# A change to a kernel

A Trainium2 kernel in Tile. Each change is traced through the code before it is run; then its result is given, and at the end why.

## The inputs

From the reference program:

~~~python
kernel_name = 'mk_cond_resid_d1_seqx_r2_c37050'
_drawn_inputs = setup_inputs
def setup_inputs(seed: int=0):
    np.random.seed(seed)
    _w = jnp.asarray
    def _rec_inputs():
        import jax
        import jax.numpy as jnp
        _rk = jax.random.key(seed)
        x = 7.22e-05 + 1 * jax.random.normal(jax.random.fold_in(_rk, 1), (8, 512, 1024), jnp.float32)
        _lenS = 512 - jax.random.randint(jax.random.fold_in(_rk, 7), (8,), 0, max(1, 512 // 4) + 1, jnp.int32)
        _lenS2 = 512 - jax.random.randint(jax.random.fold_in(_rk, 8), (8,), 0, max(1, 512 // 4) + 1, jnp.int32)
        cond_2048 = jax.random.bernoulli(jax.random.fold_in(_rk, 11), 0.5063, (8, 1024)).astype(jnp.float32)
        return (x, cond_2048)
    x, cond_2048 = _rec_inputs()
    def _L0_cond_setup():
        import jax, jax.numpy as jnp
        import numpy as np
        NH = 8
        NEG = -1e+30
        key = jax.random.key(seed)
        k1, k2, k3, k4 = jax.random.split(key, 4)
        B, D, T = (4, 512, 1024)
        x = jax.random.normal(k1, (B, D, T), dtype=jnp.float32)
        mask = jax.random.randint(k2, (B, T), 0, 2).astype(jnp.float32)
        lim = float(np.sqrt(6.0 / (D + D)))
        Wq = jax.random.uniform(k3, (D, D), dtype=jnp.float32, minval=-lim, maxval=lim)
        Wo = jax.random.uniform(k4, (D, D), dtype=jnp.float32, minval=-lim, maxval=lim)
        return {'x': x, 'mask': mask, 'Wq': Wq, 'Wo': Wo}
    _L0_cond_all = _L0_cond_setup()
    _L0_cond_in = {k: v for k, v in _L0_cond_all.items() if k in ('Wq', 'Wo')}
    del _L0_cond_all
    return {'x': x, 'cond_2048': cond_2048, 'L0_cond_Wq': _L0_cond_in['Wq'], 'L0_cond_Wo': _L0_cond_in['Wo']}
def setup_inputs(seed=0):
    import zlib
    import numpy as np
    out = dict(_drawn_inputs(seed))
    spreads = {}
    factors = {}
    for name, (base, spread) in spreads.items():
        noise = np.random.default_rng([zlib.crc32(name.encode()), seed]).standard_normal(out[name].shape)
        drawn = base * np.exp(spread * noise) if base else spread * noise
        out[name] = jnp.asarray(drawn.astype(out[name].dtype))
    for name, factor in factors.items():
        out[name] = (out[name] * factor).astype(out[name].dtype)
    return out
~~~

## The kernel

This version passes the check below. Parts that the changes do not touch are left out, as marked.

~~~python
import math
from collections import defaultdict, deque
from contextlib import ExitStack
import concourse.bass as bass
import concourse.tile as tile
from concourse import mybir
from concourse.masks import make_identity
from concourse._compat import with_exitstack
F32 = mybir.dt.float32
I32 = mybir.dt.int32
AF = mybir.ActivationFunctionType
ALU = mybir.AluOpType
AX = mybir.AxisListType
PSUM = bass.MemoryType.PSUM
# ... lines 15 to 18 left out
Q = 32
SHORT = 536
LONG = 576
TINY = 1e-26
@with_exitstack
def attention_of_all_tokens(ctx, tc, x, mask, out, ident, wqT, woT):
    nc = tc.nc
    B, D, T = x.shape
    P = 128
    DK = D // NH
    SCALE = 1.0 / math.sqrt(DK)
    ND = D // P
    NT = T // P
    NB = 512
    NN = T // NB
    G = NB // P
    A = P // Q
    sb = ctx.enter_context(tc.tile_pool(name="gsb", bufs=2))
    ps = ctx.enter_context(tc.tile_pool(name="gps", bufs=2, space=PSUM))
    dr = ctx.enter_context(tc.tile_pool(name="gdr", bufs=2, space=DRAM))
# ... lines 39 to 41 left out
    def load_batch(b):
        xs[b] = []
        for c in range(ND):
            xt = sb.tile([P, T], F32, tag="x", name=f"x_{b}_{c}", bufs=ND)
# ... lines 46 to 63 left out
    def prep_tasks(b, pr):
        nm = f"{b}_{pr}"
        qT = sb.tile([P, T], F32, tag="qT", name=f"qT_{nm}", bufs=1)
        def project(n):
            cols = slice(n * NB, (n + 1) * NB)
            pq = bank(f"pq_{nm}_{n}")
# ... lines 70 to 89 left out
        def values():
# ... lines 91 to 99 left out
        if (b, pr) not in vds:
# ... lines 101 to 108 left out
    es, rs, sums, ris, tes, rbs, cTs, avs = {}, {}, {}, {}, {}, {}, {}, {}
    def scores(u):
        b, pr, h, c = u
        nm = "%d_%d_%d_%d" % u
# ... lines 113 to 136 left out
        b, pr, h, c = u
# ... lines 138 to 144 left out
        b, pr, h = head
        nm = "%d_%d_%d" % head
        ri = ris.pop(head)
        pt = bank(f"pr_{nm}")
# ... lines 149 to 151 left out
        row = dr.tile([NT, P], F32, tag="row", name=f"row_{nm}")
# ... lines 153 to 159 left out
    def attend(head, part):
        b, pr, h = head
        nm = "%d_%d_%d" % head
# ... lines 163 to 165 left out
        av = avs[head]
# ... lines 167 to 207 left out
    def output(b, ec, n):
        nm = f"{b}_{ec}_{n}"
# ... lines 210 to 212 left out
        po = bank(f"po_{nm}")
# ... lines 214 to 228 left out
    with tc.manual_schedule():
# ... lines 230 to 236 left out
        for i in range(len(heads) + 1):
            head = heads[i] if i < len(heads) else None
            before = heads[i - 1] if i else None
# ... lines 240 to 270 left out
def attention_of_kept_tokens(ctx, tc, x, mask, wq, wo, out, ident, wqT, woT, verdict, flag):
    nc = tc.nc
    B, D, T = x.shape
    P = 128
    DK = D // NH
    SCALE = 1.0 / math.sqrt(DK)
    ND = D // P
    NT = T // P
    NB = 512
    NN = T // NB
    A = P // Q
# ... lines 282 to 284 left out
    NC = -(-LONG // P)
    LAST = NC - 1
    LP = LAST * P
    W = NC * P
    QW = LP + DK
    E = NB // 2
    assert LP < SHORT < LONG == QW and DK == P // 2 and TA == NT * Q
    NK = KH = END = SH = SW = 0
    sizes, places = [], []
    heads = [slice(h * DK, (h + 1) * DK) for h in range(2)]
    def fit_to(n):
        nonlocal NK, KH, END, SH, SW
        NK, KH, END = n, n // 2, n - LP
        SH = Q if END <= Q else DK
        SW = SH * ND
        sizes[:] = [P] * LAST + [DK]
        places[:] = [slice(END + c * P, END + (c + 1) * P) for c in range(LAST)] + [slice(0, END)]
    sb = ctx.enter_context(tc.tile_pool(name="fsb", bufs=2))
    ps = ctx.enter_context(tc.tile_pool(name="fps", bufs=2, space=PSUM))
    dr = ctx.enter_context(tc.tile_pool(name="fdr", bufs=2, space=DRAM))
    keep = ctx.enter_context(tc.tile_pool(name="keep", bufs=1))
# ... lines 306 to 316 left out
    sums = [keep.tile([P, 2, NC], F32, name=f"sums_{i}") for i in range(2)]
# ... lines 318 to 322 left out
    rows_of_x = [dr.tile([T + 1, D], F32, name=f"xd_{b}", bufs=1) for b in range(B)]
    def banks(name, tag="t"):
        return ps.tile([P, 2, NB], F32, tag=tag, name=name, bufs=2 if tag == "s" else 1)
    def flip(to, block, r):
        nc.tensor.matmul(to, block, ident[heads[r], heads[r]], start=True, stop=True)
    behind = mybir.DependencyInfo(mybir.DependencyClass.Sync, mybir.DependencyReason.DATA)
    reads = {}
    def follow(mm, read):
        if read:
            tc.add_manual_dep(mm.ins, read, behind, reason="other row tiles' banks")
    weights = {}
    xs, xbars, xins, xcs, searches = {}, {}, {}, {}, {}
    stores = [[], []]
    def by_quarters(t):
        return t.rearrange("(k f) (a t) -> a f k t", k=K, a=A)
# ... lines 338 to 345 left out
    def load_piece(b, i, queue=None):
        half, a = divmod(i, A)
# ... lines 348 to 352 left out
        )
    def load_natural(b, r, to):
        features = x[b].rearrange("(d p) t -> d p t", d=ND)
# ... lines 356 to 370 stand in the diff
        nc.vector.transpose(
            xt.rearrange("p i (k f) -> p i k f", f=Q),
            in_blocks(xs[b], b)[:, i * n : (i + 1) * n],
        )
        def store():
            nc.sync.dma_start(by_tokens(rows_of_x[b][:T, :])[:, i * n : (i + 1) * n, :], xt)
        stores[1].append(store)
    def end_rows(b):
        nc.gpsimd.dma_start(rows_of_x[b][T : T + 1, :], seen["zero"])
    def add_features(b, i):
# ... lines 381 to 383 left out
        nc.vector.tensor_reduce(xbars[b][:, ks], xs[b][:, ks, :], axis=AX.X, op=ALU.add)
    def place_ranks(b):
        rank = sb.tile([P, T], F32, tag="rank", name=f"rank_{b}", bufs=1)
        found = sb.tile([P, NC], F32, tag="found", name=f"found_{b}")
        if b:
            source = sb.tile([P, NC], I32, tag="source", name=f"source_{b}")
        else:
            source = keep.tile([P, NC], I32, name="source_0")
# ... lines 392 to 398 left out
    def search(b, i):
        rank, found, source = searches[b]
# ... lines 401 to 403 left out
        nc.vector.tensor_scalar(
            junk[:, :n], rank[:, i * P :], key[:, col], 0.0, ALU.is_le, ALU.add, accum_out=found[:, col]
        )
        nc.vector.tensor_scalar(source[:, col], found[:, col], float(i * P), None, ALU.add)
    def gather(b, i):
# ... lines 409 to 411 left out
        xin = sb.tile([P, D], F32, tag="xin", name=f"xin_{b}_{i}", bufs=NC)
# ... lines 413 to 423 left out
    def collect(b, i, pt, at=256):
        n = sizes[i]
        xin, xc = xins[b][i], place_columns(b)
        for d in range(ND):
            for r in range(n // DK):
                for c in range(2):
                    flip(
                        pt[heads[c], r, at + d * DK : at + (d + 1) * DK],
                        xin[heads[r], d * P + c * DK : d * P + (c + 1) * DK],
                        r,
                    )
        def end(copy=nc.vector.tensor_copy):
            if i < LAST:
                copy(
                    xc[:, :, i * P : (i + 1) * P].rearrange("p d (r n) -> p r d n", r=2),
                    pt[:, :, at : at + E].rearrange("p r (d n) -> p r d n", d=ND),
                )
            else:
                copy(
                    xc[:, :, LP:NK],
                    pt[:, 0, at : at + E].rearrange("p (d n) -> p d n", d=ND)[:, :, :END],
                )
        return end
    def spread_mean(b):
        wide = sb.tile([P, T], F32, tag="junk", name=f"wide_{b}", bufs=1)
        nc.vector.tensor_tensor(
            wide[:, :D].rearrange("p (k f) -> p k f", f=Q),
# ... lines 451 to 455 left out
    def put_mean(b, pt, wide):
        xc = place_columns(b)
        at = 384
# ... lines 459 to 468 left out
        def end():
            half = sb.tile([P, ND], F32, tag="half", name=f"half_{b}")
            nc.vector.tensor_copy(half, pt[:, 0, at : at + ND])
            nc.vector.tensor_tensor(xc[:, :, NK], half, pt[:, 1, at : at + ND], ALU.add)
        return end
# ... lines 474 to 486 stand in the diff
            pqs[pair] = banks(f"pq_{b}_{pr}")
        pq = pqs[pair]
        for d in range(ND):
            for r in range(2):
                hf = r ^ sweep
                n = KH + hf
                for c in range(2):
                    mm = nc.tensor.matmul(
                        pq[heads[c], hf, :n],
                        wqT[heads[r], d, pr * P + c * DK : pr * P + (c + 1) * DK],
                        xcs[b][heads[r], d, hf * KH : hf * KH + n],
                        start=(sweep == 0 and d == 0),
                        stop=(sweep == 1 and d == ND - 1),
                    )
                    if sweep == 1 and d == r == c == 0:
# ... lines 502 to 514 stand in the diff
            for d in range(ND):
                nc.tensor.matmul(
                    pq[:, hf, :n],
                    wqT[:, d, pr * P : (pr + 1) * P],
                    xcs[b][:, d, hf * KH : hf * KH + n],
# ... lines 520 to 522 left out
            nc.scalar.copy(qT[:, hf * KH : (hf + 1) * KH], pq[:, hf, :KH])
        fill_queries(pair, pq)
    def turn_values(pair, pt):
        qT = qTs[pair]
        v = vs[pair] = sb.tile([P, NC, P], F32, tag="v", name="v_%d_%d" % pair, bufs=2)
        for i in range(LAST):
            for h in range(2):
                for c in range(2):
                    at = i * P + c * DK
                    flip(
# ... lines 533 to 542 stand in the diff
        for h in range(2):
            for c in range(2):
                flip(pt[heads[c], h, :DK], qT[heads[h], LP:QW], h)
        def end():
            copy = nc.vector.tensor_copy(
                v[:, LAST, :].rearrange("p (h d) -> p h d", h=2), pt[:, :, :DK]
            )
            reads["values"] = copy.ins.name
        return end
    squares = {}
    def square(pair):
        sq = squares[pair] = sb.tile([P, NC, P], F32, tag="sq", name="sq_%d_%d" % pair, bufs=1)
        nc.scalar.activation(sq[:, :LAST, :], vs[pair][:, :LAST, :], AF.Square)
    def top_of(pair):
        nm = "%d_%d" % pair
        sq, v = squares.pop(pair), vs[pair]
        nc.vector.tensor_tensor(sq[:, LAST, :], v[:, LAST, :], v[:, LAST, :], ALU.mult)
        lengths = sb.tile([P, 2 * NC], F32, tag="len", name=f"len_{nm}")
        nc.vector.tensor_reduce(
# ... lines 562 to 564 left out
            op=ALU.add,
# ... lines 566 to 569 left out
        b, pr = pair
        nm = f"{b}_{pr}"
# ... lines 572 to 583 left out
        b, pr = pair
        nm = f"{b}_{pr}"
# ... lines 586 to 591 left out
    def scores(pair, c):
        qT, nm = qTs[pair], "%d_%d_%d" % (*pair, c)
        acc = sums[pair[1] % 2]
        if c < LAST:
            e = sb.tile([P, 2, 2, KH], F32, tag="e", name=f"e_{nm}", bufs=4)
            s = [banks(f"s_{nm}_{h}", "s") for h in range(2)]
            for hf in range(2):
                for h in range(2):
                    for r in range(2):
                        to = slice(r * DK, (r + 1) * DK)
# ... lines 602 to 610 left out
        else:
            e = sb.tile([P, 2, KH], F32, tag="el", name=f"el_{nm}")
            s = banks(f"s_{nm}", "s")
            for h in range(2):
                for hf in range(2):
                    to = slice(hf * DK, (hf + 1) * DK)
# ... lines 617 to 636 left out
    def weigh(pair, c, cross, read=None):
        v, e = vs[pair], es[pair, c]
        first = (pair, c) not in begun
# ... lines 640 to 655 left out
    def weigh_behind(pair, before, c, read):
        cross = c in (2, 4)
        if c == 0:
            if before:
                weigh(before, LAST - 1, cross, read)
                weigh(before, LAST, cross)
        elif c == 1:
            weigh(pair, 0, cross)
        else:
            weigh(pair, c - 2, cross, read)
            weigh(pair, c - 1, cross)
# ... lines 667 to 671 left out
    def end_values(pair):
        copy = nc.scalar.copy(by_halves(place_contexts(pair)), avs.pop(pair)[:, :, :KH])
        reads["contexts"] = copy.ins.name
    def end_values_last(pair):
        cT, av = place_contexts(pair), avs.pop(pair)
# ... lines 677 to 682 left out
        pt = banks("rb_%d" % pair[1])
# ... lines 684 to 696 left out
        b, pr = pair
# ... lines 698 to 709 left out
        b, pr = pair
# ... lines 711 to 713 left out
        row = rows[pair] = dr.tile([2, NC, A, Q], F32, tag="row", name=f"row_{b}_{pr}")
# ... lines 715 to 719 left out
        row = rows.pop(pair)
# ... lines 721 to 727 left out
    def sum_last(pair):
        rb = rbs[pair]
        end = rb[:, LP : LP + DK]
# ... lines 731 to 744 left out
    def products(po, b, i, sweep, read=None):
        for pr in range(ND):
# ... lines 747 to 759 left out
        for pr in range(ND):
# ... lines 761 to 769 left out
    def place_result(b, i):
        return sb.tile([P, D], F32, tag="oc", name=f"oc_{b}_{i}", bufs=3)
    def store_result(b, i, oc, queue):
        od = place_outputs(b)
        if i < LAST:
            queue.dma_start(od[places[i], :], oc)
            return
        for j in range(P // SH):
            queue.dma_start(
                od[places[i], j * SW : (j + 1) * SW], oc[(j + 1) * SH - END : (j + 1) * SH, :SW]
            )
    def output(b, i, sweep, read=None):
        if sweep == 0:
            pos[b, i] = banks("po_%d_%d" % (b, i))
        products(pos[b, i], b, i, sweep, read)
        if sweep == 0:
            return
        oc = place_result(b, i)
        nc.scalar.copy(oc.rearrange("p (s e) -> p s e", s=2), pos.pop((b, i))[:, :, :E])
        store_result(b, i, oc, nc.gpsimd)
    def short_output(b, po, at):
        oc = place_result(b, LAST)
        half = sb.tile([P, E], F32, tag="short", name=f"short_{b}", bufs=1)
        nc.vector.tensor_copy(half[:, :SW], po[:, 0, at : at + SW])
        nc.vector.tensor_tensor(oc[:, :SW], half[:, :SW], po[:, 1, at : at + SW], ALU.add)
        store_result(b, LAST, oc, nc.gpsimd)
    partials = {}
    def whole_products(po, b, i, first, last):
        for pr in range(first, last):
            if i < LAST:
                at, n, w = i * P, P, D
            else:
                at, n, w = NK - SH, SH, SW
            for j in range(P // n):
                nc.tensor.matmul(
                    po[j * n : (j + 1) * n, :w],
                    cTs[b, pr][:, at : at + n],
                    woT[:, pr, j * w : (j + 1) * w],
                    start=(pr == first),
                    stop=(pr == last - 1),
                )
# ... lines 811 to 836 stand in the diff
        gs[b, i] = g
    def finish_blocks(b, i):
        if i == 0:
            wholes[b] = sb.tile([P, K, TA], F32, tag="x", name=f"whole_{b}", bufs=2)
        nc.vector.transpose(
            in_blocks(wholes[b], b)[:, i],
            gs.pop((b, i)).rearrange("p (k f) -> p k f", f=Q),
        )
    def store_whole(b, i, queue=None):
        half, a = divmod(i, A)
        ks = slice(half * K // 2, (half + 1) * K // 2)
        (queue or nc.sync).dma_start(
            by_quarters(out[b])[a][:, ks, :], wholes[b][a * Q : (a + 1) * Q, ks, :]
        )
    def fetch_last(b):
        for i in range(NT):
            tag, bufs = ("xin", NC) if i < NC else ("g", NT)
            g = sb.tile([P, D], F32, tag=tag, name=f"g_{b}_{i}", bufs=bufs)
            most = min(NK, END + (i + 1) * P)
# ... lines 856 to 862 left out
    def fetch(b, i):
        nc.gpsimd.indirect_dma_start(
# ... lines 865 to 868 left out
            compute_op=ALU.add,
        )
    residual = []
    def load_residual(r):
        t = sb.tile([P, ND, NK + 1], F32, tag="xc", name=f"residual_{r}", bufs=2)
        load_natural(B - 1, r, t[:, :, :NB])
        residual.append(t)
    def finish_tokens(b, i):
        r, at = divmod(i * P, NB)
        xr = residual[r][:, :, at : at + P]
        pt = banks(f"o_{b}_{i}", ("t", "av")[i % 2])
        o = pt[:, 0, :].rearrange("p (d t) -> p d t", d=ND)
# ... lines 881 to 887 stand in the diff
        for store in stores[1]:
            store()
        stores[1] = stores[0]
        stores[0] = []
    pairs = [(b, pr) for b in range(B) for pr in range(ND)]
    def load_weights(w, nm, queue=None):
        weights[nm] = []
        for e in range(ND):
# ... lines 896 to 908 stand in the diff
            for r in range(2):
                for c in range(2):
                    at = d * P + c * DK
                    flip(
                        pt[heads[c], r, e * DK : (e + 1) * DK],
                        weights["wo"][e][heads[r], at : at + DK],
                        r,
                    )
        nc.scalar.copy(
            woT[:, d, :].rearrange("p (e r m) -> p r e m", e=ND, r=2),
            pt[:, :, :E].rearrange("p r (e m) -> p r e m", e=ND),
        )
    def early():
        BC = B * NT
# ... lines 923 to 925 left out
        rowed = seen["rowed"] = keep.tile([BC, P], F32, name="rowed")
        x0 = sb.tile([P, ND, T], F32, tag="x", name="x_0", bufs=2)
        for r in range(NN):
# ... lines 929 to 935 stand in the diff
        load_weights(wq, "wq")
        make_identity(nc, ident)
        ones = keep.tile([P, P], F32, name="ones")
# ... lines 939 to 941 left out
        before = keep.tile([BC, B, NT], F32, name="before")
        same = keep.tile([BC, B], F32, name="same")
# ... lines 944 to 950 left out
        nc.gpsimd.tensor_copy(before, same.unsqueeze(2).to_broadcast([BC, B, NT]))
        where(before, before, [[NT, B], [1, NT]], ALU.is_gt, 0, -1)
        nc.gpsimd.iota(
            key, pattern=[[P, NC]], base=0, channel_multiplier=1, allow_small_or_imprecise_dtypes=True
# ... lines 955 to 957 left out
        nc.vector.tensor_reduce(
            within, ident.rearrange("p (a f) -> p f a", a=A), axis=AX.X, op=ALU.add
        )
        seen["zero"] = keep.tile([1, D], F32, name="zero")
# ... lines 962 to 967 left out
        nc.vector.tensor_reduce(totals[:, 0:1], mrow, axis=AX.X, op=ALU.add)
        nc.vector.tensor_tensor(odd, mrow, mrow, ALU.mult)
        nc.vector.tensor_tensor(odd, odd, mrow, ALU.not_equal)
        nc.vector.tensor_reduce(totals[:, 1:2], odd, axis=AX.X, op=ALU.add)
        nc.vector.tensor_copy(spread, totals.unsqueeze(2).to_broadcast([BC, 2, P]))
        pt = banks("mcol_t")
        pr = pt[:, 1, :]
        nc.tensor.transpose(pt[:, 0, :BC], mrow, ident[:BC, :BC])
        mcol = keep.tile([P, BC], F32, name="mcol")
        nc.scalar.copy(mcol, pt[:, 0, :BC])
        nc.tensor.matmul(pr[:BC, :P], mcol, upto, start=True, stop=False)
        nc.tensor.matmul(
            pr[:BC, :P], before.rearrange("p b c -> p (b c)"), spread[:, 0, :], start=False, stop=True
        )
        pk = banks("kept_t", "av")[:, 0, :]
        nc.tensor.matmul(pk[:, 0:B], spread[:, 0, :], same, start=True, stop=True)
        nc.tensor.matmul(pk[:, B : B + 1], spread[:, 1, :], ones[:BC, 0:1], start=True, stop=True)
        rank = keep.tile([BC, P], F32, name="rank_row")
        nc.scalar.copy(rank, pr[:BC, :P])
        seen["upto"], seen["before"] = upto, before
# ... lines 988 to 991 left out
        pt = banks("rank_t", "s")
        for i in range(NT):
            r, at = divmod(i, NT // NN)
            nc.tensor.matmul(
                pt[:, r, at * P : (at + 1) * P],
                ident[:BC, i : i + 1].to_broadcast([BC, P]),
                rank,
                start=True,
                stop=True,
# ... lines 1001 to 1010 stand in the diff
        nc.vector.tensor_scalar(verdict, most[:, 0:1], float(2 * T), None, ALU.min)
        nc.vector.memset(low, 1.0)
        nc.vector.memset(lowest, 1.0)
        nc.vector.memset(flag, 1)
        for i in range(NC):
# ... lines 1016 to 1022 left out
        )
        for b in (0, B - 1):
            nc.sync.dma_start(
                rowed[b * NT : (b + 1) * NT, :], mask[b].rearrange("(c p) -> c p", p=P)
# ... lines 1027 to 1036 stand in the diff
        nc.vector.tensor_scalar(
            blanks[:DK, :, LAST], kept[:DK, :], -1.0, float(KH), ALU.mult, ALU.add
        )
        nc.vector.tensor_scalar(blanks[:DK, :, LAST], blanks[:DK, :, LAST], 0.0, None, ALU.max)
        nc.vector.tensor_scalar(
            blanks[DK:P, :, LAST], kept[DK:P, :], -1.0, float(NK), ALU.mult, ALU.add
        )
        nc.vector.tensor_scalar(
            blanks[DK:P, :, LAST], blanks[DK:P, :, LAST], float(KH), None, ALU.min
        )
    def rank_rows():
        BC = B * NT
        rowed = seen["rowed"]
        total = sb.tile([BC, 1], F32, tag="total", name="row_totals", bufs=1)
        nc.vector.tensor_reduce(total, rowed, axis=AX.X, op=ALU.add)
        wide = sb.tile([BC, P], F32, tag="junk", name="row_spread", bufs=1)
        nc.vector.tensor_copy(wide, total.to_broadcast([BC, P]))
        pt = banks("row_t", "av")
        nc.tensor.transpose(pt[:, 0, :BC], rowed, ident[:BC, :BC])
        turned = sb.tile([P, BC], F32, tag="turned", name="row_turned", bufs=1)
        nc.vector.tensor_copy(turned, pt[:, 0, :BC])
        nc.tensor.matmul(pt[:BC, 1, :P], turned, seen["upto"], start=True, stop=False)
        nc.tensor.matmul(
            pt[:BC, 1, :P],
            seen["before"].rearrange("p b c -> p (b c)"),
# ... lines 1062 to 1065 left out
        rank = seen["rank"] = sb.tile([BC, P], F32, tag="rank_rows", name="rank_rows", bufs=1)
        nc.vector.tensor_copy(rank, pt[:BC, 1, :P])
        nc.sync.dma_start(ranks, rank)
    def place_all():
        mrow, rank = seen["rowed"], seen["rank"]
        home, wrap = homes
        nc.vector.tensor_scalar(home, rank, float(-NK), None, ALU.add)
        nc.vector.tensor_tensor(home, home, mrow, ALU.mult)
        nc.vector.tensor_scalar(home, home, float(NK - 1 + END), None, ALU.add)
        nc.vector.tensor_scalar(wrap, home, float(NK), float(-NK), ALU.is_ge, ALU.mult)
        nc.vector.tensor_tensor(home, home, wrap, ALU.add)
# ... lines 1077 to 1080 left out
            nc.sync.dma_start(placed[:, :B, :], places_of.rearrange("b (p i) -> p b i", i=NT))
            nc.sync.dma_start(placed[:, B, :], places_of[B - 1].rearrange("(c p) -> p c", p=P))
        seen["placed"] = placed
    def turn_places():
        nc.vector.tensor_copy(block_origin, seen["placed"][:, :B, :])
        nc.vector.tensor_copy(origin, seen["placed"][:, B, :])
    def plan():
        todo = defaultdict(list)
        def put(at, task, *args, rank=0):
            todo[at].append((rank, task, args))
        def middle(ahead, take):
            pt = banks("v_%d_%d" % ahead)
            ends = [turn_values(ahead, pt)]
            if take:
# ... lines 1095 to 1103 stand in the diff
            ends = [turn_last_values(ahead, pt)]
            if take:
                ends.append(collect(*take, pt, P))
            if mean:
                ends.append(put_mean(mean, pt, seen.pop(("wide", mean))))
            if short is not None:
                short_products(pt, short, P)
            for end in ends:
                end()
            if short is not None:
                short_output(short, pt, P)
            top_of(ahead)
# ... lines 1116 to 1119 left out
            seen["wide", b] = spread_mean(b)
        takes, lasts, means, shorts = {}, {}, {}, {}
        for n in range(1, B):
# ... lines 1123 to 1146 stand in the diff
                lasts[n - 1, 2], means[n - 1, 0] = (n, LAST), n
                put((m, 1, 4), load_ranks, n, rank=2)
            for i, at in enumerate(loads):
                put(at, load_piece, n, i, rank=1)
            for i, at in enumerate(turns):
                put(at, turn, n, i, rank=20)
            for i, at in enumerate(feats):
                put(at, add_features, n, i, rank=21)
            b, pr = [at for at in means if means[at] == n][0]
            put((b, pr, 3), widen, n, rank=19)
# ... lines 1157 to 1168 stand in the diff
            shorts[b + 2, 0] = b
        for p, (b, pr) in enumerate(pairs[:-1]):
            ahead = pairs[p + 1]
            if p:
                put((b, pr, 0), project, ahead, 0, rank=6)
# ... lines 1174 to 1180 stand in the diff
                begin_end,
                ahead,
                lasts.get((b, pr)),
                means.get((b, pr)),
                shorts.get((b, pr)),
                rank=-2,
            )
            put((b, pr, 4), end_end, ahead, rank=7)
        for b in range(B - 1):
            m = b + 2
# ... lines 1191 to 1226 stand in the diff
        put((last, 3, 2), begin_outputs, last, (0, LAST), rank=11)
        put((last, 3, 3), begin_outputs, last, (1, 2), rank=11)
        put((last, 3, 4), begin_outputs, last, (3,), rank=11)
        for d in range(ND):
            put((0, d // 2, 3 + d % 2), turn_outputs, d, rank=12)
        put((0, 1, 1), place_all, rank=1)
        put((0, 1, 3), load_places, rank=1)
        put((0, 2, 1), turn_places, rank=1)
        for b in range(2, B):
            put((0, 2, b % NC), end_rows, b, rank=2)
        return todo
    def late(n):
        fit_to(n)
        for d in (ods, pqs, pos, xcs, es, partials, reads):
# ... lines 1241 to 1243 left out
        for i in range(NC):
            gather(0, i)
        count_blanks()
        for i in range(2 * A):
# ... lines 1248 to 1252 left out
        nc.vector.tensor_scalar(xcs[0][:, :, NK], seen["xbar"], 1.0 / T, None, ALU.mult)
        for i in range(NC):
            pt = banks(f"xc_0_{i}", ("av", "t")[i % 2])
            collect(0, i, pt, 0)()
        project_first(pairs[0])
        pt = banks("v_0_0", "s")
        turn_values(pairs[0], pt)()
        square(pairs[0])
        pt = banks("x_0_0", "s")
# ... lines 1262 to 1268 left out
        for p, pair in enumerate(pairs):
            b, pr = pair
            before = pairs[p - 1] if p else None
            second = pairs[p - 2] if p > 1 else None
            final = p + 1 == len(pairs)
            for c in range(NC):
# ... lines 1275 to 1277 left out
                        if low <= rank < high:
                            task(*args)
                run(-9, 0)
# ... lines 1281 to 1289 stand in the diff
                        inv = inverses(before)
                    else:
                        invert(before)
# ... lines 1293 to 1298 stand in the diff
                    spread(before, inv)
                    contexts(before)
                run(10, 99)
                issue_stores()
        last = pairs[-1]
        weigh_behind(None, last, 0, "partials")
# ... lines 1305 to 1315 stand in the diff
        )
        nc.vector.tensor_reduce(worst[:, 1:2], lowest, axis=AX.X, op=ALU.min)
        nc.vector.tensor_tensor(worst[:, 0:1], worst[:, 0:1], worst[:, 1:2], ALU.min)
        pt = banks("worst_t", "av")
        nc.tensor.transpose(pt[:1, 0, :P], worst[:, 0:1], ident)
        one = sb.tile([1, 1], F32, tag="one", name="one")
# ... lines 1322 to 1329 stand in the diff
    return early, late
@with_exitstack
def turn_all_weights(ctx, tc, weights, ident):
    nc = tc.nc
    P, ND, D = weights[0][1].shape
    sb = ctx.enter_context(tc.tile_pool(name="wsb", bufs=2 * ND))
    ps = ctx.enter_context(tc.tile_pool(name="wps", bufs=2, space=PSUM))
    for k, (w, wT) in enumerate(weights):
        rows = []
        for e in range(ND):
            t = sb.tile([P, D], F32, tag="w", name=f"w_{k}_{e}")
            nc.sync.dma_start(t, w[e * P : (e + 1) * P, :])
            rows.append(t)
        for d in range(ND):
            pt = ps.tile([P, D], F32, tag="wt", name=f"wt_{k}_{d}")
            for e in range(ND):
                nc.tensor.transpose(
                    pt[:, e * P : (e + 1) * P], rows[e][:, d * P : (d + 1) * P], ident
                )
            nc.scalar.copy(wT[:, d, :], pt)
@with_exitstack
def kernel_body(
# ... lines 1352 to 1355 left out
    wq: bass.AP,
    wo: bass.AP,
    out: bass.AP,
):
    nc = tc.nc
    B, D, T = x.shape
    P = 128
    ND = D // P
    const = ctx.enter_context(tc.tile_pool(name="const", bufs=1))
    ident = const.tile([P, P], F32, name="ident")
    wqT = const.tile([P, ND, D], F32, name="wqT")
# ... lines 1367 to 1409 left out
~~~

## The check

Each version is built for the chip and then run in the instruction-level simulator with its race detector on. The run must end, and the outputs must be finite and agree with the reference within bounds. A version can fail by a data race, a semaphore race, a deadlock, NaN or inf, wrong values, a read of memory that it has not written, or a refusal by the build. The simulator fills memory that was never written with NaN and refuses most reads of bytes that still belong to an earlier tile. Tile gives a tile its slot at its first write; tiles of one tag take their slots in the order in which the code first writes them, while other ready work may be reordered; a deadlock over slots is found when the kernel is built.

## Change 1, to the kernel above

~~~diff
--- before.py
+++ after.py
@@ -356,15 +356,18 @@
         for d in range(ND):
             nc.sync.dma_start(to[:, d, :], features[d][:, r * NB : (r + 1) * NB])
     def turn_first(i, pt, x0):
-        r, at = divmod(i * P, NB)
-        for d in range(ND):
-            nc.tensor.transpose(
-                pt[:, i % 2, d * P : (d + 1) * P], x0[:, d, i * P : (i + 1) * P], ident
-            )
-        tag = "oc" if i < 3 else "xin"
-        xt = sb.tile([P, D], F32, tag=tag, name=f"xt_0_{i}", bufs=3 if i < 3 else NC)
-        nc.scalar.copy(xt, pt[:, i % 2, :])
-        nc.gpsimd.dma_start(rows_of_x[0][i * P : (i + 1) * P, :], xt)
+        for j in range(2):
+            for d in range(ND):
+                at = (i + j) * P
+                nc.tensor.transpose(
+                    pt[:, j, d * P : (d + 1) * P], x0[:, d, at : at + P], ident
+                )
+        for j in range(2):
+            k = i + j
+            tag = "oc" if k < 3 else "xin"
+            xt = sb.tile([P, D], F32, tag=tag, name=f"xt_0_{k}", bufs=3 if k < 3 else NC)
+            nc.scalar.copy(xt, pt[:, j, :])
+            nc.gpsimd.dma_start(rows_of_x[0][k * P : (k + 1) * P, :], xt)
     def turn(b, i):
         n = NT // NQ
         xt = sb.tile([P, n, D], F32, tag="xt", name=f"xt_{b}_{i}", bufs=2)
@@ -474,13 +477,13 @@
     qTs, qms, vs, tops, biases, shares, pqs = {}, {}, {}, {}, {}, {}, {}
     def place_queries(pair):
         nm = "%d_%d" % pair
-        qTs[pair] = sb.tile([P, QW], F32, tag="qT", name=f"qT_{nm}", bufs=2)
-        qms[pair] = sb.tile([P, 1], F32, tag="qm", name=f"qm_{nm}", bufs=4)
-        return qTs[pair], qms[pair]
+        qTs[pair] = sb.tile([P, QW + 1], F32, tag="qT", name=f"qT_{nm}", bufs=2)
+        return qTs[pair]
     def fill_queries(pair, pq):
-        if QW > NK:
-            nc.scalar.copy(qTs[pair][:, NK:QW], pq[:, 1, KH - (QW - NK) : KH])
-        nc.vector.tensor_copy(qms[pair], pq[:, 1, KH : KH + 1])
+        nc.scalar.copy(qTs[pair][:, NK : QW + 1], pq[:, 1, KH - (QW - NK) : KH + 1])
+    def keep_mean(pair):
+        qms[pair] = sb.tile([P, 1], F32, tag="qm", name="qm_%d_%d" % pair, bufs=4)
+        nc.vector.tensor_copy(qms[pair], qTs[pair][:, QW : QW + 1])
     def project(pair, sweep, read=None):
         b, pr = pair
         if sweep == 0:
@@ -502,13 +505,13 @@
                         follow(mm, reads[read])
         if sweep == 0:
             return
-        qT, qm = place_queries(pair)
+        qT = place_queries(pair)
         copy = nc.scalar.copy(qT[:, :NK].rearrange("p (s k) -> p s k", s=2), pq[:, :, :KH])
         reads["queries"] = copy.ins.name
         fill_queries(pair, pqs.pop(pair))
     def project_first(pair):
         b, pr = pair
-        qT, qm = place_queries(pair)
+        qT = place_queries(pair)
         for hf in range(2):
             pq = banks(f"pq_{b}_{pr}_{hf}", ("t", "av")[hf])
             n = KH + hf
@@ -533,10 +536,11 @@
                         pt[heads[c], h, i * DK : (i + 1) * DK], qT[heads[h], at : at + DK], h
                     )
         def end():
-            nc.vector.tensor_copy(
+            copy = nc.vector.tensor_copy(
                 v[:, :LAST, :].rearrange("p c (h d) -> p h c d", h=2),
                 pt[:, :, :E].rearrange("p h (c d) -> p h c d", c=LAST),
             )
+            reads["turned"] = copy.ins.name
         return end
     def turn_last_values(pair, pt):
         qT, v = qTs[pair], vs[pair]
@@ -811,26 +815,33 @@
     def whole_output(b, chunks):
         po = banks("po_%d_%d" % (b, chunks[0]))
         for j, i in enumerate(chunks):
+            whole_products(po[:, j, :], b, i, 0, ND)
+        for j, i in enumerate(chunks):
             n = D if i < LAST else SW
-            whole_products(po[:, j, :], b, i, 0, ND)
             oc = place_result(b, i)
             nc.scalar.copy(oc[:, :n], po[:, j, :n])
             store_result(b, i, oc, nc.gpsimd)
     def begin_outputs(b, chunks):
         po = banks("pa_%d_%d" % (b, chunks[0]))
         for j, i in enumerate(chunks):
+            whole_products(po[:, j, :], b, i, 0, ND - 1)
+        for j, i in enumerate(chunks):
             n = D if i < LAST else SW
-            whole_products(po[:, j, :], b, i, 0, ND - 1)
             pa = sb.tile([P, D], F32, tag="xin", name=f"pa_{b}_{i}", bufs=NC)
             copy = nc.scalar.copy(pa[:, :n], po[:, j, :n])
             reads["partials"] = copy.ins.name
             partials[i] = pa
-    def end_output(b, i, po):
-        n = D if i < LAST else SW
-        whole_products(po, b, i, ND - 1, ND)
-        oc = place_result(b, i)
-        nc.vector.tensor_tensor(oc[:, :n], po[:, :n], partials[i][:, :n], ALU.add)
-        store_result(b, i, oc, nc.sync)
+    def end_outputs(b, chunks, tag):
+        po = banks("po_%d_%d" % (b, chunks[0]), tag)
+        for j, i in enumerate(chunks):
+            whole_products(po[:, j, :], b, i, ND - 1, ND)
+        def end():
+            for j, i in enumerate(chunks):
+                n = D if i < LAST else SW
+                oc = place_result(b, i)
+                nc.vector.tensor_tensor(oc[:, :n], po[:, j, :n], partials[i][:, :n], ALU.add)
+                store_result(b, i, oc, nc.scalar)
+        return end
     def load_rows(b, i):
         g = sb.tile([P, D], F32, tag="g", name=f"g_{b}_{i}", bufs=NT)
         nc.sync.dma_start(g, by_tokens(rows_of_x[b][:T, :])[:, i, :])
@@ -881,7 +892,7 @@
         for d in range(ND):
             nc.tensor.transpose(o[:, d, :], gs[b, i][:, d * P : (d + 1) * P], ident)
         nc.vector.tensor_tensor(xr, o, xr, ALU.add)
-        nc.scalar.dma_start(
+        (nc.sync, nc.scalar)[i % 2].dma_start(
             out[b, :, i * P : (i + 1) * P].rearrange("(d p) t -> p d t", d=ND), xr
         )
     def issue_stores():
@@ -896,13 +907,14 @@
             t = sb.tile([P, D], F32, tag="g", name=f"{nm}_{e}", bufs=NT)
             (queue or nc.sync).dma_start(t, w[e * P : (e + 1) * P, :])
             weights[nm].append(t)
-    def turn_weights(nm, d, pt):
-        to = pt[:, d % 2, :]
-        for e in range(ND):
-            nc.tensor.transpose(
-                to[:, e * P : (e + 1) * P], weights[nm][e][:, d * P : (d + 1) * P], ident
-            )
-        nc.scalar.copy(wqT[:, d, :], to)
+    def turn_weights(pt, first):
+        for d in range(2):
+            for e in range(ND):
+                at = (first + d) * P
+                nc.tensor.transpose(
+                    pt[:, d, e * P : (e + 1) * P], weights["wq"][e][:, at : at + P], ident
+                )
+        nc.scalar.copy(wqT[:, first : first + 2, :], pt)
     def turn_outputs(d):
         pt = banks(f"wo_t{d}")
         for e in range(ND):
@@ -929,7 +941,7 @@
             load_natural(0, r, x0[:, :, r * NB : (r + 1) * NB])
         n = P // NT
         for h in range(2):
-            nc.gpsimd.dma_start(
+            nc.sync.dma_start(
                 given.rearrange("(g h) (i t) -> h g i t", h=2, t=n)[h],
                 mask.rearrange("b (a i h t) -> h (b a) i t", a=A, i=NT, h=2)[h],
             )
@@ -1001,10 +1013,8 @@
             )
         nc.scalar.copy(searches[0][0].rearrange("p (r n) -> p r n", r=NN), pt)
         pt = None
-        for i in range(NT):
-            if i % 2 == 0:
-                pt = banks(f"xt_0_{i}", ("s", "t", "av", "s")[i // 2])
-            turn_first(i, pt, x0)
+        for i in range(0, NT, 2):
+            turn_first(i, banks(f"xt_0_{i}", ("s", "t", "av", "s")[i // 2]), x0)
         nc.vector.tensor_scalar(key[DK:P, LAST:NC], key[DK:P, LAST:NC], float(-DK), None, ALU.add)
         nc.vector.tensor_reduce(most[:, 0:1], kept, axis=AX.X, op=ALU.max)
         nc.vector.tensor_tensor(most[:, 0:1], most[:, 0:1], most[:, 1:2], ALU.add)
@@ -1027,10 +1037,8 @@
             )
         xbar = seen["xbar"] = keep.tile([P, ND], F32, name="xbar_0")
         nc.vector.tensor_reduce(xbar, x0, axis=AX.X, op=ALU.add)
-        for d in range(ND):
-            if d % 2 == 0:
-                pt = banks(f"wq_t{d}", ("t", "av")[d // 2])
-            turn_weights("wq", d, pt)
+        for d in range(0, ND, 2):
+            turn_weights(banks(f"wq_t{d}", ("t", "av")[d // 2]), d)
     def count_blanks():
         for c in range(LAST):
             nc.vector.tensor_scalar(blanks[:, :, c], kept, -1.0, float(NK), ALU.mult, ALU.add)
@@ -1095,9 +1103,11 @@
                 ends.append(collect(*take, pt))
             for end in ends:
                 end()
-        def alone(take):
-            pt = banks("xc_%d_%d" % take)
-            collect(*take, pt)()
+        def alone(*taken):
+            pt = banks("xc_%d_%d" % taken[0])
+            ends = [collect(*take, pt, E * j) for j, take in enumerate(taken)]
+            for end in ends:
+                end()
         extra = {}
         def begin_end(ahead, take, mean, short):
             pt = extra[ahead] = banks("x_%d_%d" % ahead, "s")
@@ -1123,24 +1133,26 @@
             m = n - 2
             if n == 1:
                 loads = []
-                turns = [(0, 0, 1), (0, 0, 1), (0, 0, 2), (0, 0, 2)]
-                finds = [(0, 0, 0), (0, 0, 0), (0, 1, 0), (0, 1, 0), (0, 1, 1)]
-                feats = [(0, 1, 1), (0, 1, 1), (0, 1, 2), (0, 1, 2)]
-                pulls = [(0, 1, 0), (0, 1, 1), (0, 1, 2), (0, 1, 3), (0, 1, 4)]
-                turned = [(0, 1, 4), (0, 2, 2), (0, 2, 3), (0, 2, 4)]
-                means[0, 2], lasts[0, 2] = n, (n, LAST)
+                turns = [(0, 0, 0), (0, 0, 1), (0, 1, 0), (0, 1, 1)]
+                finds = [(0, 0, 0), (0, 0, 1), (0, 0, 2), (0, 1, 0), (0, 1, 1)]
+                feats = [(0, 0, 2), (0, 1, 2), (0, 1, 2), (0, 2, 0)]
+                pulls = [(0, 1, 3), (0, 1, 4), (0, 1, 4), (0, 2, 0), (0, 2, 0)]
+                turned = [(0, 2, 2), (0, 2, 3), (0, 2, 4), None]
+                means[0, 2], lasts[0, 2] = n, (n, 3)
+                put((0, 2, 4), alone, (n, 2), (n, LAST), rank=12)
             elif n == 2:
                 loads = [(0, 0, 2 + i // 3) for i in range(8)]
                 turns = [(0, 2, 0), (0, 2, 1), (0, 3, 0), (0, 3, 1)]
                 finds = [(0, 2, 1), (0, 3, 0), (0, 3, 1), (1, 0, 0), (1, 1, 0)]
-                feats = [(0, 3, 2), (0, 3, 2), (0, 3, 2), (1, 0, 2)]
+                feats = [(0, 3, 2), (0, 3, 2), (1, 0, 1), (1, 0, 1)]
                 pulls = [(0, 3, 4), (1, 0, 0), (1, 0, 1), (1, 0, 3), (1, 1, 1)]
                 turned = [(1, 0, 2), (1, 0, 4), (1, 1, 2), (1, 2, 2)]
             else:
-                loads = [(m - 1, 3, i // 2) for i in range(8)]
-                turns = [(m, 0, 0), (m, 0, 1), (m, 0, 2), (m, 0, 2)]
+                slots = [(m - 1, i // NC, i % NC) for i in range(ND * NC)]
+                loads = slots[10:18]
+                turns = [(m, 0, 0), (m, 0, 2), (m, 1, 0), (m, 1, 2)]
                 finds = [(m, 2, 0), (m, 3, 0), (m + 1, 0, 0), (m + 1, 1, 0), (m + 1, 1, 1)]
-                feats = [(m, 1, 0), (m, 1, 1), (m, 1, 2), (m, 1, 2)]
+                feats = [(m, 0, 1), (m, 0, 2), (m, 1, 1), (m, 1, 2)]
                 pulls = [(m, 2, 4), (m, 3, 3), (m + 1, 0, 3), (m + 1, 1, 3), (m + 1, 1, 4)]
                 turned = [(m, 3, 2), (m + 1, 0, 2), (m + 1, 1, 2), (m + 1, 2, 2)]
             if n > 1:
@@ -1157,12 +1169,10 @@
             for i in range(NC):
                 put(finds[i], search, n, i, rank=18)
                 put(pulls[i], gather, n, i, rank=2)
-                if i == LAST:
+                if n == 1 and i in (2, 3) or i == LAST:
                     continue
                 if turned[i][2] == 2:
                     takes[turned[i][:2]] = (n, i)
-                elif turned[i] == (0, 1, 4):
-                    lasts[0, 1] = (n, i)
                 else:
                     put(turned[i], alone, (n, i), rank=12)
         for b in range(B - 2):
@@ -1174,7 +1184,7 @@
                 put((b, pr, 1), project, ahead, 1, "contexts", rank=11)
             else:
                 put((b, pr, 0), project, ahead, 1, "bias", rank=6)
-            put((b, pr, 2), middle, ahead, takes.get((b, pr)), rank=11)
+            put((b, pr, 2), middle, ahead, takes.get((b, pr)), rank=6)
             put((b, pr, 3), square, ahead, rank=11)
             put(
                 (b, pr, 4),
@@ -1191,36 +1201,38 @@
             slots = [(m, i // NC, i % NC) for i in range(ND * NC)]
             if b < B - 2:
                 for i in range(LAST - 1):
-                    put((b + 1, i + 1, 3), output, b, i, 0, rank=6)
+                    put((b + 1, i + 1, 3), output, b, i, 0, rank=11)
                     put((b + 1, i + 1, 4), output, b, i, 1, "values", rank=6)
-                put((m, 0, 3), output, b, LAST - 1, 0, rank=6)
+                put((m, 0, 3), output, b, LAST - 1, 0, rank=11)
                 put((m, 0, 4), output, b, LAST - 1, 1, "values", rank=6)
-                firsts, fetches = slots[2:10], slots[7:15]
+                firsts, fetches = slots[4:12], slots[7:15]
                 ends = [(2, 2), (2, 2), (2, 2), (3, 0), (3, 1), (3, 2), (3, 2), (3, 2)]
                 if b == B - 3:
-                    fetches = [slots[7 + i // 2] for i in range(NT)]
+                    firsts, fetches = slots[:NT], [slots[7 + i // 2] for i in range(NT)]
                     ends = [(1, 4), (2, 0), (2, 0), (2, 1), (2, 1), (2, 2), (2, 2), (2, 3)]
                 ends = [(m, *at) for at in ends]
                 if b < B - 3:
-                    sends = [(m + 1, i // NC, i % NC) for i in range(8)]
+                    sends = [(m, 3, 4)] + [(m + 1, i // NC, i % NC) for i in range(7)]
                 else:
                     sends = [(m, 2, 4)] + [(m, 3, i // 2) for i in range(7)]
             else:
-                for i, at in enumerate([(7, 1, 3), (7, 1, 4), (7, 2, 3), (7, 2, 4)]):
+                m = B - 1
+                for i, at in enumerate([(1, 2), (1, 3), (1, 4), (2, 2)]):
                     chunks = (i,) if i < LAST - 1 else (LAST - 1, LAST)
-                    put(at, whole_output, b, chunks, rank=11)
-                firsts = [(7, 2, 0), (7, 2, 1), (7, 2, 2), (7, 2, 2), (7, 2, 3), (7, 2, 3)]
-                firsts += [(7, 2, 4), (7, 2, 4)]
-                fetches = [(7, 3, 1 + i // 2) for i in range(NT)]
-                ends = [(7, 3, 3), (7, 3, 4), (7, 3, 4)]
-                sends = []
+                    put((m, *at), whole_output, b, chunks, rank=6 if at[1] == 4 else 13)
+                firsts = [(2, 0), (2, 1), (2, 1), (2, 2), (2, 2), (2, 3), (2, 3), (2, 4)]
+                firsts = [(m, *at) for at in firsts]
+                fetches = [(2, 4)] * 2 + [(3, i // 2) for i in range(6)]
+                fetches = [(m, *at) for at in fetches]
+                ends = [(m, 3, 1 + i // 2) for i in range(NT)]
+                sends = [(m, 3, 4)] * NT
             for i in range(NT):
                 put(firsts[i], load_rows, b, i, rank=1)
                 put(fetches[i], fetch, b, i, rank=3)
             for i, at in enumerate(ends):
                 put(at, finish_blocks, b, i, rank=22)
             for i, at in enumerate(sends):
-                put(at, store_whole, b, i, rank=4)
+                put(at, store_whole, b, i, rank=4 if b < B - 2 else 30)
         last = B - 1
         put((last, 1, 3), load_residual, 0, rank=8)
         put((last, 2, 3), load_residual, 1, rank=8)
@@ -1281,9 +1293,12 @@
                 scores(pair, c)
                 run(0, 1)
                 run(5, 10)
-                weigh_behind(
-                    pair, before, c, "queries" if c == 2 and p and not final else "scores"
-                )
+                read = "scores"
+                if final and c > 2:
+                    read = "partials"
+                elif not final and c > 1 and (p or c > 2):
+                    read = ("queries", "turned", "values")[c - 2]
+                weigh_behind(pair, before, c, read)
                 if c == 0 and before:
                     end_values(before)
                     if final:
@@ -1293,6 +1308,8 @@
                 if c == 1 and before and not final:
                     load_inverses(before)
                 run(1, 5)
+                if c == 1:
+                    keep_mean(pair)
                 if c == 1 and second:
                     contexts(second)
                 if final and c == 1:
@@ -1305,11 +1322,12 @@
         spread(last, inverses(last))
         sum_last(last)
         end_values_last(last)
-        po = [banks("po_%d" % i, tag) for i, tag in enumerate(("t", "s", "s"))]
-        for j, i in enumerate((0, LAST, *range(1, LAST))):
-            end_output(B - 1, i, po[j // 2][:, j % 2, :])
-        for i in range(3, NT):
-            finish_blocks(B - 2, i)
+        ends = [
+            end_outputs(B - 1, chunks, tag)
+            for chunks, tag in (((0, LAST), "t"), ((1, 2), "s"), ((3,), "s"))
+        ]
+        for end in ends:
+            end()
         worst = sb.tile([P, 2], F32, tag="worst", name="worst")
         nc.vector.tensor_reduce(
             worst[:, 0:1], low.rearrange("p h c -> p (h c)"), axis=AX.X, op=ALU.min
@@ -1322,8 +1340,6 @@
         nc.vector.tensor_reduce(one, pt[:1, 0, :P], axis=AX.X, op=ALU.min)
         nc.vector.tensor_scalar(one, one, TINY, None, ALU.is_lt)
         nc.vector.tensor_copy(flag, one)
-        for i in range(2 * A):
-            store_whole(B - 2, i)
         fetch_last(B - 1)
         for i in range(NT):
             finish_tokens(B - 1, i)
~~~

### Trace

1. Hunks in order.
- `turn_first`: eight transposes fill both banks of `pt`, then two scalar copies; tags "oc" and "xin".
- `place_queries`, `fill_queries`, `keep_mean`: `qT` grows to `QW + 1`; one scalar copy carries the mean column; `qm` is filled later from `qT` on VectorE.
- `project`, `project_first`: take the single return value.
- `turn_values`: records `reads["turned"]`.
- `whole_output`, `begin_outputs`, `end_outputs`: all matmuls come before the copies; final stores move to `nc.scalar`.
- `finish_tokens`: store queue alternates.
- `turn_weights`: two banks, one copy.
- Mask DMA: gpsimd to sync.
- `early`: both loops step by 2.
- `alone`: several takes at offset `E * j`.
- Plan tables: slots for turns, finds, feats, pulls, loads, `middle` (rank 11 to 6), `output` sweep 0 (rank 6 to 11), and batch B-2's ending.
- Main loop: new `read` choice and `keep_mean`.
- Tail: three `end_outputs`; `finish_blocks` and `store_whole` for B-2 are removed.

2. Numbers: B=8, D=512, T=1024, ND=4, NT=8, NC=5, LAST=4, LP=512, QW=576, DK=64, E=256. PSUM holds "s" at 2×2 banks, "t" at 2 and "av" at 2, eight banks in all, unchanged.

3. Is the new slice of `fill_queries` consistent?
- n=576: KH=288, so the source is 288:289 and the destination 576:577, one column each.
- n=536: KH=268, so the source is 228:269 and the destination 536:577, 41 columns each.
- Bank 1 is written for `n = KH + hf` = KH+1 columns, so column KH exists and lands in `qT[:, QW]`.
- The VectorE read of `pq` is gone, leaving ScalarE as its only reader.

4. Does `keep_mean` read `qT` while it is live? It is called at (pair, c=1), and "qT" has two slots. The tile of `ahead` is first written in `project` sweep 1 and takes the slot of `before`, whose `keep_mean` ran one pair earlier. Column 576 of `pair` was written by `fill_queries` during the previous pair, or by `project_first`. The consumers of `qms` are in lines left out; no printed line looks the entry up before c=1.

5. `turn_first(0)` transposes tokens 0:128 into bank 0 and 128:256 into bank 1, giving k=0,1 on "oc". With i=2, k=2 goes on "oc" and k=3 on "xin". With i=6, k=6,7 go on "xin". That is three "oc" tiles for 3 slots and five "xin" tiles for 5. `turn_weights` with first=0 and 2 writes `wqT[:, 0:2]` and `[:, 2:4]`, shape [128,2,512] against `pt`, so all four blocks are covered. The Trainium skill, "Advanced Engine Details and Errata", states that one instruction may read several PSUM banks on trn2.

6. Is the mask DMA legal on sync? The Trainium skill, "DMA: Bandwidth & Descriptors", restricts casting DMAs to GpSimd. `mask` is float32 and `mrow` goes through a transpose with the F32 `ident`. The declaration of `given` is left out. The runs are t=16 contiguous elements, far below the descriptor limit.

7. Batch 1 gathers and collects.
- Turns end at (0,1,1), and their stores are issued by `issue_stores` at the end of that slot or the next, before the first pull at (0,1,3).
- Finds end at (0,1,1).
- Pulls 3 and 4 at (0,2,0) bring the batch to five "xin" tiles in five slots; batch 0's were collected in `late`.
- Chunk 0 is a take at (0,2,2), chunk 1 runs `alone` at (0,2,3), and chunk 3 runs in `begin_end` at (0,2,4) with `at=P`. That covers columns 128:384, between values at 0:64 and the mean at 384.
- Chunks 2 and 4 share one `alone`, at 0:256 and 256:512, all flips before the copies.
- All five chunks are written before `project` of (1,0) at (0,3,0). Feats end at (0,2,0), ahead of `widen` at (0,2,3).

8. Do the "x" slots (two) cycle?
- Batch 1's last read is the feat at (0,2,0).
- Batch 3 loads at `slots[10:18]`, (0,2,0) to (0,3,2), at rank 1, and needs batch 1's slot, whose release is that feat at rank 21 of the same slot. Before the change these loads began at (0,3,0).
- The load waits on sync. The feat runs on VectorE and needs only batch 1's data.
- Sync work issued behind the load is consumed later, such as the stores after `turn`. No printed VectorE instruction before the feat needs a sync DMA behind that load.
- Later batches: `whole_0` is first written at (2,2,2), and batch 5 loads from (2,2,0). Batch 3 is released at (1,1,2) and batch 4 at (2,1,2), so both slots are free.
- Batch 6 loads from (3,2,0) and needs the slot of `whole_0`, whose sends end at (3,1,1). `whole_1` at (3,2,2) takes batch 5's slot, free since (3,1,2). The sends were moved one slot earlier, and this fits.
- `whole_6` at (7,3,1) follows `whole_4`, sent by (7,1,1). `whole_5` is sent by (7,3,3).

9. Is the order for batch 6 sound? Outputs run at (7,1,2), (7,1,3), (7,1,4) and (7,2,2), the last covering chunks 3 and 4. `contexts(second)` for (6,3) runs at (7,1,1), before the first. Fetches start at (7,2,4), after all stores. Fetch i≥2 sits at (3,(i-2)//2), and end i at (3,1+i//2), later for every i. Ends 6 and 7 at (7,3,4) have rank 22 and the sends rank 30, so all eight blocks precede the stores. The removed tail is fully replaced.

10. Do the "g" slots (eight) cycle? For b=5, m=7, firsts run (7,0,0) to (7,1,2); batch 4's blocks ended at (6,3,2). Batch 6's firsts follow batch 5's ends tile by tile: (2,0) after (1,4), (2,1) after (2,0), the last at (2,4) after (2,3). For b=1, firsts start at (3,0,4), after batch 0 ends at (2,3,2). Fetch i at `slots[7+i]` follows load i at `slots[4+i]`.

11. Does each `read` key exist?
- "turned" is set by `turn_values(pairs[0], pt)()` after `reads` is cleared, and again by `middle` at c=2.
- "values" is set by `begin_end` at rank -2 of c=4.
- "partials" is set at (7,3,2) rank 11, before final c=3.
- At c=2, `middle` now runs just before `weigh_behind`, and the follow is on "queries" from c=1, an earlier copy, so there is no cycle.
- These edges guard TensorE row-tile writes into shared banks. The bodies of `weigh`, `products` and `end_end` are left out, so the sufficiency of the new choice cannot be traced.

12. Tail: `end_outputs` takes one "t" tile and two "s" tiles, which fit. Five "oc" tiles rotate through three slots, each released by its scalar-queue store, which waits on the VectorE add before it. Each add has a single PSUM input.

13. Forecast. No printed line gives a certain fault. The possible ones rank as follows: a PSUM row-tile race from the moved `middle` and `output` ranks with the new `read` keys, then a slot deadlock at batch 3's earlier load. The riskiest new access that can be traced is `keep_mean` reading `qTs[pair][:, QW : QW + 1]`. It is closed by `nc.scalar.copy(qTs[pair][:, NK : QW + 1], ...)`, which writes that column first. The version is expected to pass.

Verdict before the run: it passes the check (chance of passing: 66 in 100).

### Result

The version failed with a data race.

~~~text
PsumBankConflict: PSUM bank conflict (core 0): PE WRITE(av_0_0_591) and the earlier PE WRITE(av_0_0_591) both use PSUM bank 2, partitions 0-31, and nothing orders them: the earlier instruction is PE instruction #251 and engine PE is only synchronized with PE instructions through #244. PSUM collision: two Tensor Engine matmuls from different row tiles (stationary operands at SBUF partitions 64 and 0, tiling mode 64x64) write the same PSUM bank quadrant (partitions 0-63 and 0-63) without ordering. The PE array runs different row tiles of one tiling mode concurrently; on trn2 this is NRT error 1004 (PSUM_COLLISION) at 4 or more fp32 columns per matmul and silently wrong sums at 1-2 columns.
Prior Instruction I-642 :  PE Matmult out=[dt.float32@av_0_0_591_set:[[1024, 64], [1, 268]]] in=[dt.float32@e_0_0_1_578_set+68608:[[1072, 64], [1, 268]], dt.float32@v_0_0_479_set+41088:[[640, 64], [1, 64]]] start_tensor_calc=False stop_tensor_calc=False tile_size=(64, 64) tile_position=(64, 0) 
Current Instruction I-666 :  PE Matmult wait:S[DVE_49]>=73 out=[dt.float32@av_0_0_591_set:[[1024, 64], [1, 268]]] in=[dt.float32@e_0_0_1_578_set:[[1072, 64], [1, 268]], dt.float32@v_0_0_479_set+128:[[640, 64], [1, 64]]] start_tensor_calc=False stop_tensor_calc=False tile_size=(64, 64) tile_position=(0, 0) 
~~~

## Trying a fix

Both matmuls write `av_0_0_591` for chunk 1 of pair (0, 0). The prior one, PE #251, has its stationary operand `v` at partition 64; the current one, I-666, at partition 0. PE is known complete only through #244. `weigh_behind` starts chunk 1 at c=2, with `cross` true, and resumes it at c=3 with `cross` false, where row tiles likely swap banks. The resuming sweep now follows "turned". But the change moved `middle` to rank 6, and `run(5, 10)` comes before `weigh_behind`. So the flips, and the copy that waits for them, precede the first sweep, which that copy cannot cover. A repair must put the flips behind it. Rank 11 does so through `run(10, 99)` and keeps the new keys. "queries", "values" and "partials" already come from matmuls issued after the sweep they guard.

~~~diff
--- before.py
+++ after.py
@@ -1185,5 +1185,5 @@
             else:
                 put((b, pr, 0), project, ahead, 1, "bias", rank=6)
-            put((b, pr, 2), middle, ahead, takes.get((b, pr)), rank=6)
+            put((b, pr, 2), middle, ahead, takes.get((b, pr)), rank=11)
             put((b, pr, 3), square, ahead, rank=11)
             put(
~~~

At rank 11 the flips of `middle` are issued after the c=2 sweeps, so the "turned" copy waits for PE instructions beyond them, and the c=3 sweep waits for that copy. No tile or space is added. The "t" bank is still taken by `middle` ahead of rank 12 and 13 users. The failing version was built, which speaks against slot deadlocks; a second race in left-out bodies remains the main risk. Chance of passing: 82 in 100.

The patched version passed the check.

The run confirms that rank 11 removes the reported conflict and that no second fault shows in the simulator; the patched version was not run on a chip. The patch cures the fault: the "turned" copy now waits for flips issued after the c=2 weighs. It gives up one part of the change, `middle` at rank 6. That row tiles swap banks is a guess at the left-out body of `weigh`, marked "likely". The sentence "A repair must put the flips behind it" is too strict: the key for c=3 is printed as well and could go back to "scores", which the kernel before the change used there. That repair was not run for the reported pair.

## Why change 1 failed

The rule, in the message and in the Trainium skill, "PSUM — Partial Sum Buffer", is that software must order different row tiles of one tiling mode that write one bank and quadrant. Before the change the c=3 sweep followed "scores". The line that sets this key is left out; if it names the read made by the c=3 call of `scores`, its matmuls come after the c=2 weighs. The c=3 `scores` matmuls lie between the two writes, so actual overlap on a chip is unsettled (not run).

The trace in hindsight. Step 11 reached the place and asked the wrong question. It noted "At c=2, `middle` now runs just before `weigh_behind`" and concluded "so there is no cycle". Its claim that the follow at c=2 is on "queries" is false for the reported pair: with p=0, `(p or c > 2)` leaves `read` at "scores". It checked that each key exists, not which matmuls each key's copy comes after, and closed with "the sufficiency of the new choice cannot be traced". Step 8 also puts "the search tasks" ahead of the feat in (0,2,0), but the printed `finds` place none there: batch 1's end at (0,1,1) and batch 2's begin at (0,2,1). This has no part in the fault.

The printed lines were enough to suspect the race: `cross = c in (2, 4)`, the `follow` reason "other row tiles' banks", and the key and rank chosen for c=3 could be compared without the body of `weigh`.

Step 13's "The version is expected to pass" was false, although it ranked this race first among the possible faults. Its "No printed line gives a certain fault" holds only because the body of `weigh` is left out. Its second suspicion, a slot deadlock at batch 3's earlier load, is no fault: the patched version keeps those loads and builds.

To carry over. When a manual dependency keeps PE row tiles apart in a PSUM bank by following another engine's copy, and a change moves either the key or the task's rank, check that the copy waits for the last write from the other row tile, or for a matmul issued after it.
